# A change to a kernel

A Trainium2 kernel in raw Bass. Each change is traced through the code before it is run; then its result is given, and at the end why.

## The inputs

From the reference program:

~~~python
kernel_name = 'mk_macaron_d1_jaxref_r4_f59096'
_drawn_inputs = setup_inputs
def setup_inputs(seed: int=0):
    np.random.seed(seed)
    _w = jnp.asarray
    def _L0_attn_setup():
        import jax, jax.numpy as jnp
        import numpy as np
        B, S, D = (2, 512, 512)
        HQ = 16
        DH = D // HQ
        key = jax.random.key(seed)
        ks = jax.random.split(key, 9)
        sd = 1.0 / np.sqrt(D)
        return {'x': jax.random.normal(ks[0], (B, S, D), jnp.float32), 'Wq': jax.random.normal(ks[1], (D, D), jnp.float32) * sd, 'bq': jnp.zeros((D,), jnp.float32), 'Wk': jax.random.normal(ks[2], (D, DH), jnp.float32) * sd, 'bk': jnp.zeros((DH,), jnp.float32), 'Wv': jax.random.normal(ks[3], (D, DH), jnp.float32) * sd, 'bv': jnp.zeros((DH,), jnp.float32), 'Wo': jax.random.normal(ks[4], (D, D), jnp.float32) * sd, 'bo': jnp.zeros((D,), jnp.float32)}
    _L0_attn_in = _L0_attn_setup()
    def _L0_ffn_setup():
        import jax, jax.numpy as jnp
        import numpy as np
        TOPK = 6
        CAP = 256
        ROUTE_SCALE = 1.0
        key = jax.random.key(seed)
        k = jax.random.split(key, 6)
        B, T, C = (2, 512, 512)
        E, H, HS = (64, 64, 128)
        std = 0.01
        return {'x': jax.random.normal(k[0], (B, T, C), jnp.float32), 'w_gate': jax.random.normal(k[1], (C, E), jnp.float32) * std, 'w_shared_up': jax.random.normal(k[2], (C, 2 * HS), jnp.float32) * std, 'w_shared_down': jax.random.normal(k[3], (HS, C), jnp.float32) * std, 'w_up': jax.random.normal(k[4], (E, C, 2 * H), jnp.float32) * std, 'w_down': jax.random.normal(k[5], (E, H, C), jnp.float32) * std}
    _L0_ffn_in = _L0_ffn_setup()
    _d = {'L0_attn_x': _L0_attn_in['x'], 'L0_attn_Wq': _L0_attn_in['Wq'], 'L0_attn_bq': _L0_attn_in['bq'], 'L0_attn_Wk': _L0_attn_in['Wk'], 'L0_attn_bk': _L0_attn_in['bk'], 'L0_attn_Wv': _L0_attn_in['Wv'], 'L0_attn_bv': _L0_attn_in['bv'], 'L0_attn_Wo': _L0_attn_in['Wo'], 'L0_attn_bo': _L0_attn_in['bo'], 'L0_ffn_w_gate': _L0_ffn_in['w_gate'], 'L0_ffn_w_shared_up': _L0_ffn_in['w_shared_up'], 'L0_ffn_w_shared_down': _L0_ffn_in['w_shared_down'], 'L0_ffn_w_up': _L0_ffn_in['w_up'], 'L0_ffn_w_down': _L0_ffn_in['w_down']}
    _x0 = _d['L0_attn_x']
    _d['L0_attn_x'] = jax.random.normal(jax.random.fold_in(jax.random.key(seed), 1), (2, 2048, 512), dtype=_x0.dtype)
    del _x0
    return _d
def setup_inputs(seed=0):
    import zlib
    import numpy as np
    out = dict(_drawn_inputs(seed))
    spreads = {'L0_attn_bq': (0.0, 0.8),
     'L0_attn_bk': (0.0, 0.8),
     'L0_attn_bv': (0.0, 0.1),
     'L0_attn_bo': (0.0, 0.1)}
    factors = {'L0_ffn_w_gate': 8.0,
     'L0_ffn_w_shared_up': 8.0,
     'L0_ffn_w_shared_down': 8.0,
     'L0_ffn_w_up': 8.0,
     'L0_ffn_w_down': 8.0}
    for name, (base, spread) in spreads.items():
        noise = np.random.default_rng([zlib.crc32(name.encode()), seed]).standard_normal(out[name].shape)
        drawn = base * np.exp(spread * noise) if base else spread * noise
        out[name] = jnp.asarray(drawn.astype(out[name].dtype))
    for name, factor in factors.items():
        out[name] = (out[name] * factor).astype(out[name].dtype)
    return out
~~~

## The kernel

This version passes the check below. Parts that the changes do not touch are left out, as marked.

~~~python
from contextlib import ExitStack
import concourse.bass as bass
from concourse import mybir
F32 = mybir.dt.float32
F32R = mybir.dt.float32r
BF16 = mybir.dt.bfloat16
U32 = mybir.dt.uint32
ALU = mybir.AluOpType
ACT = mybir.ActivationFunctionType
X = mybir.AxisListType.X
P = 128
B, S, C = 2, 2048, 512
N = B * S
NT = N // P
CK = C // P
E, H, HS = 64, 64, 128
TOPK, CAP = 6, 256
# ... lines 18 to 20 left out
TURN = 4
NTURN = NT // TURN
DH, HQ = 32, 16
HG = 4
QT = 512
STEPS = S // P
CHUNKS = N // QT
GPC = HQ // HG
GROUPS = CHUNKS * GPC
A = 32
def begin(eng, *sems):
    for s in sems:
        eng.sem_inc(s, A)
class Memory:
    def __init__(self, nc, ctx, tag):
        self.nc, self.ctx, self.tag, self.made = nc, ctx, tag, []
    def sb(self, name, shape, dt=F32):
        return self.ctx.enter_context(self.nc.sbuf_tensor(f"{self.tag}_{name}", shape, dt))
    def ps(self, name, shape, dt=F32):
        return self.ctx.enter_context(self.nc.psum_tensor(f"{self.tag}_{name}", shape, dt))
    def sem(self, name):
        self.made.append(self.nc.alloc_semaphore(f"{self.tag}_{name}"))
        return self.made[-1]
# ... lines 44 to 51 left out
        "ident": m.sb("ident", [P, P]),
# ... lines 53 to 61 left out
        "pool_on": m.sem("pool_on"),
# ... lines 63 to 83 left out
            pool.sem_inc(k["pool_on"], 1)
# ... lines 85 to 89 left out
            pool.sem_inc(k["pool_on"], 1)
    return k
def route(nc, tag, k, wts, x_d, xn_d, sums, copy_x):
    w_gate, w_su, w_sd = wts
    RING = 4 * TURN
    x_view = x_d.rearrange("(i t p) c -> i p t c", t=TURN, p=P)
    row_view = xn_d[0:N, :].rearrange("(i t p) c -> i p t c", t=TURN, p=P)
    with ExitStack() as ctx:
# ... lines 98 to 108 left out
        xT = m.sb("xT", [P, 4, CK, P])
# ... lines 110 to 122 left out
        own = m.sb("own", [P, TURN, E])
# ... lines 124 to 127 left out
        slots_f = m.sb("slots", [P, CAP])
        free = m.sb("free", [P, E, HALVES])
        pT = m.ps("pT", [P, 2, CK, P])
# ... lines 131 to 134 left out
        s_w = m.sem("w")
# ... lines 136 to 138 left out
        s_ve = m.sem("ve")
        s_rs = m.sem("rs")
        s_xn = m.sem("xn")
        s_tr = m.sem("tr")
        s_xT = m.sem("xT")
# ... lines 144 to 161 left out
        with nc.Block() as block:
# ... lines 163 to 197 left out
            def _(pool):
# ... lines 199 to 202 left out
                    pool.sem_inc(k["pool_on"], 1)
                    pool.wait_ge(s_xn, A + t - 1)
                    pool.sem_inc(k["pool_on"], 1)
                    pool.tensor_tensor(rstd[:, t % 2:t % 2 + 1], ve[:, t % 2:t % 2 + 1], k["half"][:, :], ALU.pow
                                       ).then_inc(s_rs, 1)
                def one_hots(t):
                    i, j = t // TURN, t % TURN
                    pool.wait_ge(s_pd, A + i + 1)
                    pool.sem_inc(k["pool_on"], 1)
                    pool.wait_ge(s_oh, A + t - 1)
                    pool.sem_inc(k["pool_on"], 1)
                    for q in range(TOPK):
                        ins = pool.tensor_scalar(hot[:, t % 2, q, :], k["place"][:, :], pos[i % 2][:, j, q:q + 1],
# ... lines 216 to 223 left out
            def _(pe):
                begin(pe, s_tr, s_up, s_dn, s_pos, s_oh)
                def transposes(t):
                    pe.wait_ge(s_xn, A + t + 1)
                    pe.wait_ge(s_xT, A + t - 1)
                    for c in range(CK):
                        ins = pe.transpose(pT[:, t % 2, c, :], xn[:, t % RING, c * P:(c + 1) * P], k["ident"][:, :])
                    ins.then_inc(s_tr, 1)
                def products(t):
                    pe.wait_ge(s_xT, A + t + 1)
                    pe.wait_ge(s_hs, A + t - 1)
                    h = t % 2
                    for c in range(CK):
                        pe.matmul(pU[:, h, 2 * HS:2 * HS + E], xT[:, t % 4, c, :], wg[:, c, :], start=c == 0,
                                  stop=c == CK - 1)
                    for o in (0, HS):
                        for c in range(CK):
                            ins = pe.matmul(pU[:, h, o:o + P], wsu[:, c, o:o + HS], xT[:, t % 4, c, :],
                                            start=c == 0, stop=c == CK - 1)
                    ins.then_inc(s_up, 1)
# ... lines 244 to 247 left out
                def positions(i):
                    pe.wait_ge(s_mask, A + i + 1)
                    pe.wait_ge(s_pd, A + i)
                    for j in range(TURN):
# ... lines 252 to 255 left out
                        ins = pe.matmul(o, k["ones"][:, :], cum[:, :], start=False, stop=True)
                    ins.then_inc(s_pos, 1)
                def enter(t):
                    i, j = t // TURN, t % TURN
                    pe.wait_ge(s_hot, A + t + 1)
                    for q in range(TOPK):
                        o = q % 2 * E
                        ins = pe.matmul(pTab[o:o + E, 0:CAP], eq[i % 2][:, j, q, :], hot[:, t % 2, q, :],
# ... lines 264 to 279 left out
                for h in range(HALVES):
                    for e in range(2):
                        ins = pe.matmul(pP[:, h * E:(h + 1) * E], slots_f[:, h * P:(h + 1) * P],
# ... lines 283 to 311 left out
            def _(dve):
# ... lines 313 to 343 left out
                def select(i):
# ... lines 345 to 351 left out
                    dve.tensor_reduce(wsum[:, :], v8[:, :, 0:TOPK], X, ALU.add).then_inc(s_sel, 1)
# ... lines 353 to 361 left out
                def picks(i):
# ... lines 363 to 369 left out
                    dve.tensor_tensor(own[:, :, :], sc[i % 3][:, :, :], mask[:, :, :], ALU.mult).then_inc(s_sel, 1)
                    with nc.allow_low_precision(reason="counts up to 32 are exact in bfloat16"):
                        dve.tensor_reduce(msum[:, :], mask[:, :, :].rearrange("p j e -> p e j"), X,
                                          ALU.add).then_inc(s_sel, 1)
# ... lines 374 to 377 left out
                def place(i):
                    base = A + 1 + i * 16
                    dve.wait_ge(s_pos, A + i + 1)
                    dve.tensor_tensor(
                        eqp[:, :, :, :], eq[i % 2][:, :, :, :],
                        pP[:, 0:TURN * E].rearrange("p (j e) -> p j e", e=E).unsqueeze(2)
                        .to_broadcast([P, TURN, TOPK, E]), ALU.mult).then_inc(s_sel, 1)
                    dve.wait_ge(s_sel, base + 14)
                    dve.tensor_tensor(cum[:, :], cum[:, :], msum[:, :], ALU.add).then_inc(s_sel, 1)
                    dve.wait_ge(s_sel, base + 15)
                    dve.wait_ge(s_hot, A + (i - 1) * TURN)
                    dve.tensor_reduce(pos[i % 2][:, :, :], eqp[:, :, :, :], X, ALU.add).then_inc(s_pd, 1)
# ... lines 390 to 412 left out
                dve.wait_ge(s_oh, A + NT)
# ... lines 414 to 422 left out
def experts(nc, tag, k, w_up, w_down, xn_d, sums):
    PAIRS = E // 2
    Q = 2 * HALVES
    RING = 4
    up_view = w_up.rearrange("(g a) (p c) h -> g p a c h", a=2, p=P)
    down_view = w_down.rearrange("(g a) h c -> g (a h) c", a=2)
    with ExitStack() as ctx:
# ... lines 430 to 433 left out
        xT = [m.sb(f"xT{b}", [P, CK, 2, CAP]) for b in range(2)]
# ... lines 435 to 438 left out
        pT = m.ps("pT", [P, 2, 512])
# ... lines 440 to 442 left out
        s_w = m.sems("w", 2)
        s_wd = m.sems("wd", 2)
        s_add = m.sems("add", 2)
# ... lines 446 to 457 left out
        with nc.Block() as block:
            @block.sync
            def _(sp):
                begin(sp, *s_w, *s_wd)
                for e in range(PAIRS):
                    sp.wait_ge(s_up, A + e - 1)
                    for a in range(2):
                        sp.dma_start(wup[e % 2][:, a, :, :], up_view[e, :, a, :, :]).then_inc(s_w[e % 2], 16)
                    sp.wait_ge(s_dn[1], A + (e - 1) * HALVES)
                    sp.dma_start(wdn[e % 2][:, :], down_view[e, :, :]).then_inc(s_wd[e % 2], 16)
                for b in range(2):
                    sp.wait_ge(s_w[b], A + 32 * PAIRS // 2)
                    sp.wait_ge(s_wd[b], A + 16 * PAIRS // 2)
            @block.gpsimd
            def _(pool):
                def gather(e):
                    if e >= RING:
                        pool.wait_ge(s_ea, A + (e - RING + 1) * HALVES)
                        pool.sem_inc(k["pool_on"], 1)
                        pool.wait_ge(s_ed, A + (e - RING + 1) * HALVES)
                        pool.sem_inc(k["pool_on"], 1)
# ... lines 479 to 484 left out
                def add_rows(e):
                    for a in range(2):
# ... lines 487 to 490 left out
                        pool.sem_inc(k["pool_on"], 1)
                        if e > 0:
                            pool.wait_ge(s_add[a], e * (16 * HALVES))
                            pool.sem_inc(k["pool_on"], 1)
                        for h in range(HALVES):
                            pool.indirect_dma_start(
                                sums[a], bass.IndirectOffsetOnAxis(ap=k["table"][:, 2 * e + a, h:h + 1], axis=0),
                                res[e % 2][:, a, h, :], None, compute_op=ALU.add, bounds_check=N + P - 1,
                                oob_is_err=True).then_inc(s_add[a], 16)
# ... lines 500 to 504 left out
                for a in range(2):
                    pool.wait_ge(s_add[a], PAIRS * (16 * HALVES))
                    pool.sem_inc(k["pool_on"], 1)
            @block.tensor
            def _(pe):
                begin(pe, s_tr, s_up, *s_dn)
                def gathered(e):
                    pe.wait_ge(s_g[e % RING], (e // RING + 1) * (16 * Q))
                    for a in range(2):
                        for half in range(2):
# ... lines 515 to 518 left out
                            for c in (2 * half, 2 * half + 1):
                                for h in range(HALVES):
                                    o = (c % 2) * CAP + h * P
                                    t = pe.transpose(pT[:, half, o:o + P],
                                                     rows[e % RING][:, a * HALVES + h, c:C:CK],
                                                     k["ident"][:, :])
                            t.then_inc(s_tr, 1)
                def up(e):
                    b = e % 2
                    pe.wait_ge(s_w[b], A + (e // 2 + 1) * 32)
# ... lines 529 to 531 left out
                    for v in range(2):
                        for c in range(CK):
                            for a in range(2):
                                t = pe.matmul(pU[b][a * H:(a + 1) * H, v, :], wup[b][:, a, c, v * H:(v + 1) * H],
                                              xT[b][:, c, a, :], start=c == 0, stop=c == CK - 1)
                    t.then_inc(s_up, 1)
                def down(e):
# ... lines 539 to 541 left out
                    for h in range(HALVES):
                        pe.wait_ge(s_ea, A + (e - 1) * HALVES + (h + 1))
                        pe.wait_ge(s_ed, A + (e - 1) * HALVES + (h + 1))
                        for a in range(2):
                            own = slice(a * H, (a + 1) * H)
                            pe.matmul(pD[:, h, a, :], hid[b][own, h * P:(h + 1) * P], wdn[b][own, :],
# ... lines 548 to 556 left out
            def _(act):
                begin(act, s_ca, s_sg, s_ea)
                def gathered(e, a):
                    act.wait_ge(s_tr, A + e * 4 + (2 * a + 1))
                    act.wait_ge(s_up, A + e - 1)
                    act.activation(xT[e % 2][:, 0:2, a, :], pT[:, 0, :].rearrange("p (c n) -> p c n", c=2),
                                   ACT.Copy).then_inc(s_ca, 1)
# ... lines 564 to 567 left out
                def weighted(e):
                    if e > 1:
                        act.wait_ge(s_add[0], (e - 1) * (16 * HALVES))
                    act.wait_ge(s_g[e % RING], (e // RING + 1) * (16 * Q))
                    for h in range(HALVES):
                        act.wait_ge(s_dn[0], A + e * HALVES + (h + 1))
                        act.activation(res[e % 2][:, 0, h, :], pD[:, h, 0, :], ACT.Copy,
                                       scale=rows[e % RING][:, h, C + 2 * e:C + 2 * e + 1]).then_inc(s_ea, 1)
# ... lines 576 to 584 left out
            def _(dve):
                begin(dve, s_cd, s_gs, s_hid, s_ed)
                def gathered(e, a):
                    dve.wait_ge(s_tr, A + e * 4 + (2 * a + 2))
                    dve.wait_ge(s_up, A + e - 1)
                    dve.tensor_copy(xT[e % 2][:, 2:4, a, :], pT[:, 1, :].rearrange("p (c n) -> p c n", c=2)
# ... lines 591 to 597 left out
                def weighted(e):
                    if e > 1:
                        dve.wait_ge(s_add[1], (e - 1) * (16 * HALVES))
                    dve.wait_ge(s_g[e % RING], (e // RING + 1) * (16 * Q))
                    for h in range(HALVES):
                        dve.wait_ge(s_dn[1], A + e * HALVES + (h + 1))
                        dve.tensor_scalar(res[e % 2][:, 1, h, :], pD[:, h, 1, :],
                                          rows[e % RING][:, HALVES + h, C + 2 * e + 1:C + 2 * e + 2], None, ALU.mult
# ... lines 606 to 616 left out
def combine(nc, tag, sums, out):
    with ExitStack() as ctx:
        m = Memory(nc, ctx, tag)
        RING = 3
        got = [[m.sb(f"got{b}{a}", [P, TURN, C]) for a in range(2)] for b in range(RING)]
        s_g = m.sems("g", RING)
        s_add = m.sem("add")
        s_out = m.sems("out", RING)
        out_view = out.rearrange("b (i p) c -> p (b i) c", p=P)
        with nc.Block() as block:
            @block.vector
            def _(dve):
                begin(dve, s_add)
                for i in range(NTURN):
                    b = i % RING
                    dve.wait_ge(s_g[b], A + (i // RING + 1) * 32)
                    dve.tensor_tensor(got[b][0][:, :, :], got[b][0][:, :, :], got[b][1][:, :, :], ALU.add
                                      ).then_inc(s_add, 1)
            @block.sync
            def _(sp):
                begin(sp, *s_out, *s_g)
                def load(i):
                    b = i % RING
                    sp.wait_ge(s_out[b], A + i // RING * 16)
                    for a in range(2):
                        src = sums[a][i * (TURN * P):(i + 1) * (TURN * P), :].rearrange("(t p) c -> p t c", p=P)
                        sp.dma_start(got[b][a][:, :, :], src).then_inc(s_g[b], 16)
                def store(i):
                    sp.wait_ge(s_add, A + i + 1)
                    sp.dma_start(out_view[:, i * TURN:(i + 1) * TURN, :], got[i % RING][0][:, :, :]
                                 ).then_inc(s_out[i % RING], 16)
                for i in range(RING):
                    load(i)
                for i in range(NTURN):
                    store(i)
                    if i + RING < NTURN:
                        load(i + RING)
                for b in range(RING):
                    sp.wait_ge(s_out[b], A + 16 * len(range(b, NTURN, RING)))
def project(nc, tag, k, w, q_d, kT, v_sb, sums, xb_d):
    wq, bq, wk, bk, wv, bv, wo, bo = w
    NORM = 3
    RING = 4
    scale = float(DH) ** -0.5
# ... lines 661 to 680 stand in the diff
        k32 = m.sb("k32", [P, QT])
# ... lines 682 to 688 stand in the diff
        s_g = m.sems("g", RING)
        s_xo = m.sems("xo", RING)
        s_add = m.sem("add")
        s_st = m.sem("st")
        s_ve = m.sem("ve")
        s_rs = m.sem("rs")
# ... lines 695 to 704 stand in the diff
        s_vb = m.sem("vb")
        s_kh = m.sem("kh")
        s_kl = m.sem("kl")
        s_q = m.sems("q", 2)
        q_view = q_d.rearrange("(c g l p) n -> c g l p n", c=CHUNKS, g=GPC, l=2)
        def slots(slot, extra=1):
            for t in range(NT + extra * TURN):
                slot(t, t // TURN, t % TURN, t // TURN % 2)
        def comes(t):
            return 0 <= t < NT
        with nc.Block() as block:
            @block.sync
            def _(sp):
# ... lines 718 to 730 stand in the diff
                        src = sums[a][i * (TURN * P):(i + 1) * (TURN * P), :].rearrange("(t p) c -> p t c", p=P)
                        sp.dma_start(got[i % RING][a][:, :, :], src).then_inc(s_g[i % RING], 16)
                def store_x(i):
                    sp.wait_ge(s_xb, A + (i + 1) * TURN)
                    dst = xb_d[i * (TURN * P):(i + 1) * (TURN * P), :].rearrange("(t p) c -> p t c", p=P)
                    sp.dma_start(dst, got[i % RING][0][:, :, :]).then_inc(s_xo[i % RING], 16)
                def store_q(c):
                    for g in range(GPC):
                        sp.wait_ge(s_hi, A + c * GPC + (g + 1))
                        sp.dma_start(q_view[c, g, 0, :, :], qhi[g % 2][:, :].bitcast(F32)).then_inc(s_q[g % 2], 16)
                        sp.wait_ge(s_lo, A + c * GPC + (g + 1))
                        sp.dma_start(q_view[c, g, 1, :, :], qlo[g % 2][:, :].bitcast(F32)).then_inc(s_q[g % 2], 16)
                for i in range(3):
                    load(i)
                for i in range(NTURN):
                    if i + 3 < NTURN:
                        load(i + 3)
                    if i > 0:
                        store_q(i - 1)
                    store_x(i)
                store_q(NTURN - 1)
                for b in range(RING):
                    sp.wait_ge(s_xo[b], A + 16 * NTURN // RING)
                for b in range(2):
# ... lines 755 to 761 stand in the diff
                    pool.tensor_tensor(rstd[:, n:n + 1], ve[:, n:n + 1], k["half"][:, 0:1], ALU.pow
                                       ).then_inc(s_rs, 1)
# ... lines 764 to 812 stand in the diff
                    act.activation(q32[g % 2][:, :], pQ[:, g % 2, :], ACT.Identity, scale=scale,
                                   bias=bqs[:, g:g + 1]).then_inc(s_q32, 1)
                    act.wait_ge(s_q32, A + i * GPC + (g + 1))
                    act.wait_ge(s_q[g % 2], A + (i * 2 + g // 2) * 32)
                    act.activation(qhi[g % 2][:, :], q32[g % 2][:, :], ACT.Copy).then_inc(s_hi, 1)
                def keys(i):
                    act.wait_ge(s_pk, A + i + 1)
                    act.activation(kT[0:3 * DH, bass.ds(i * QT, QT)], pK[0:3 * DH, :], ACT.Identity,
                                   bias=bk_sb[0:3 * DH, :]).then_inc(s_kh, 1)
# ... lines 822 to 845 stand in the diff
                    dve.wait_ge(s_g[i % RING], A + (i // RING + 1) * 32)
                    dve.tensor_tensor(x_tile(t), x_tile(t), got[i % RING][1][:, j, :], ALU.add).then_inc(s_add, 1)
                def moments(t, j):
                    dve.wait_ge(s_add, A + t + 1)
                    dve.sem_inc(k["dve_on"], 1)
                    dve.bn_stats(stats[:, j, :], x_tile(t)).then_inc(s_st, 1)
                def aggregate(t, j):
                    dve.wait_ge(s_st, A + t * 2 + 1)
                    dve.sem_inc(k["dve_on"], 1)
                    dve.bn_aggr(mv[:, j, :], stats[:, j, :]).then_inc(s_st, 1)
                def variance(t, j):
                    dve.wait_ge(s_st, A + t * 2 + 2)
                    dve.tensor_scalar(ve[:, j:j + 1], mv[:, j, 1:2], EPS, None, ALU.add).then_inc(s_ve, 1)
                def normalise(t, j):
                    dve.wait_ge(s_rs, A + t + 1)
# ... lines 861 to 878 stand in the diff
                    dve.tensor_tensor(part, k32[2 * DH:3 * DH, :], part.bitcast(F32), ALU.subtract).then_inc(s_kl, 1)
                def slot(t, i, j, b):
                    n = (j - NORM) % TURN
                    new, old, done = comes(t), comes(t - 1), comes(t - NORM)
                    if new:
                        add_sums(t, i, j)
                    if old:
                        moments(t - 1, (j - 1) % TURN)
                    if done:
# ... lines 888 to 910 stand in the diff
    with ExitStack() as ctx:
        m = Memory(nc, ctx, tag)
        kT = m.sb("kT", [P, N], F32R)
        v_sb = m.sb("v", [P, NT, DH])
        project(nc, tag + "p", k, w, q_d, kT, v_sb, sums, xb_d)
        PROBS = 4
        HALF = HG * QT // 2
        BLOCKS = S // 512
        UNITS = HG * HG
        ITEMS = UNITS * BLOCKS
        AT_HEAD = 3
        AT_STEP = (4, 5, 4, 5, 4, 5, 4, 5, 4, 4, 4, 5, 4, 4, 0, 0)
        OUT_STEPS = (4, 6, 10, 12)
        RECIPROCALS = (5, 7, 9, 11)
        wo_sb = m.sb("wo", [P, GPC, C])
        qT = [m.sb(f"qT{g}", [P, HG, QT], F32R) for g in range(GPC)]
        shift = m.sb("shift", [P, HG, HG, DH])
        mx = m.sb("mx", [P, UNITS, BLOCKS])
        prob = [m.sb(f"prob{b}", [P, HG * QT]) for b in range(PROBS)]
        pair = [m.sb(f"pair{b}", [P, HG * QT]) for b in range(2)]
        o_new = m.sb("o_new", [P, QT])
        o_n = [m.sb(f"o_n{g}", [P, QT]) for g in range(GPC)]
        d_sb = m.sb("d", [P, QT])
        xo = m.sb("xo", [P, HG, C])
        pS = m.ps("pS", [P, 3, 512])
        pO = m.ps("pO", [P, QT])
        pD = m.ps("pD", [P, QT])
        pM = m.ps("pM", [P, 3, 512])
        s_wo = m.sem("wo")
        s_q = m.sems("q", GPC)
        s_xl = m.sem("xl")
        s_xs = m.sem("xs")
        s_init = m.sem("init")
        s_sc = m.sem("sc")
        s_ex = m.sem("ex")
        s_pv = m.sem("pv")
        s_pair = m.sem("pair")
        s_sum = m.sem("sum")
        s_dc = m.sem("dc")
        s_rec = m.sem("rec")
        s_oc = m.sem("oc")
        s_on = m.sem("on")
        s_mp = m.sem("mp")
# ... lines 954 to 974 left out
        with nc.Block() as block:
            @block.sync
            def _(sp):
                begin(sp, s_wo, *s_q, s_xl, s_xs)
                view = q_d.rearrange("(c g l h d) n -> c g l d h n", c=CHUNKS, g=GPC, l=2, h=HG)
                def load(c, g):
                    for row, low in ((0, 0), (1, 1), (2, 0)):
                        src = view[bass.ds(c, 1), g, low, :, :, :].rearrange("c d h n -> (c d) h n")
                        sp.dma_start(qT[g][row * DH:(row + 1) * DH, :, :].bitcast(F32), src).then_inc(s_q[g], 16)
# ... lines 984 to 988 left out
                def load_x(c):
                    sp.dma_start(xo[:, :, :], xb_view[bass.ds(c, 1), :, :, :].rearrange("c p t n -> (c p) t n")
                                 ).then_inc(s_xl, 16)
                def store_x(c):
                    sp.wait_ge(s_mr, A + items_before(c + 1, 2))
                    sp.dma_start(xo_view[bass.ds(c, 1), :, :, :].rearrange("c p t n -> (c p) t n"), xo[:, :, :]
                                 ).then_inc(s_xs, 16)
                    sp.wait_ge(s_xs, A + 16 * (c + 1))
                def next_chunk(c):
                    for g in range(GPC):
                        sp.wait_ge(s_pv, A + (GPC * (c - 1) + (g + 1)) * STEPS)
# ... lines 1000 to 1012 left out
                for g in range(GPC):
                    sp.wait_ge(s_q[g], A + 48 * CHUNKS)
                sp.wait_ge(s_wo, A + 16)
            @block.gpsimd
            def _(pool):
                begin(pool, s_pair, s_on)
                def add_pair(G, n):
                    for f in range(2):
                        pool.wait_ge(s_ex, A + G * (STEPS * HG) + (4 * (2 * n + 1) + 2 * (f + 1)))
                        pool.sem_inc(k["pool_on"], 1)
                        if f == 0:
                            pool.wait_ge(s_sum, A + G * (STEPS // 2) + (n - 1))
                            pool.sem_inc(k["pool_on"], 1)
                        part = slice(f * HALF, (f + 1) * HALF)
                        pool.tensor_tensor(pair[n % 2][:, part], prob[2 * n % PROBS][:, part],
                                           prob[(2 * n + 1) % PROBS][:, part], ALU.add).then_inc(s_pair, 1)
                def normalise(c, g):
                    G = GPC * c + g
                    pool.wait_ge(s_oc, A + G + 1)
                    pool.sem_inc(k["pool_on"], 1)
                    pool.wait_ge(s_rec, A + (G + 1) * 4)
                    pool.sem_inc(k["pool_on"], 1)
                    if g == 0 and not (isinstance(c, int) and c == 0):
                        pool.wait_ge(s_mr, A + items_before(c, 2))
                        pool.sem_inc(k["pool_on"], 1)
# ... lines 1038 to 1049 left out
            def _(act):
                begin(act, s_ex, s_dc, s_sha)
                def exponential(G, t, h):
                    act.wait_ge(s_sc, A + G * (STEPS * HG) + (4 * t + h + 1))
                    if h == 0:
                        act.wait_ge(s_pv, A + G * STEPS + (t - PROBS + 1))
                        act.wait_ge(s_pair, A + G * STEPS + 2 * ((t - PROBS) // 2 + 1))
                    at = (HG * t + h) % 3
                    act.activation(prob[t % PROBS][:, h * QT:(h + 1) * QT], pS[:, at, :], ACT.Exp).then_inc(s_ex, 1)
                def copy_shift(G, g, h):
                    if h == 2:
                        act.wait_ge(s_x, A + G + 1)
                    act.activation(qT[g][3 * DH:4 * DH, h, :], pM[h * DH:(h + 1) * DH, 2, :], ACT.Copy
                                   ).then_inc(s_sha, 1)
                def copy_d(G):
                    act.wait_ge(s_sum, A + (G + 1) * (STEPS // 2))
                    act.wait_ge(s_on, A + G)
                    act.activation(d_sb[:, :], pD[:, :], ACT.Copy).then_inc(s_dc, 1)
                def body(c, batch):
                    for g in range(GPC):
                        G = GPC * c + g
# ... lines 1071 to 1088 left out
            def _(pe):
# ... lines 1090 to 1113 left out
                def output(base, r, c, t):
# ... lines 1115 to 1117 left out
                    for g in range(GPC):
                        ins = pe.matmul(pM[:, r % 3, :], o_n[g][:, t * P:(t + 1) * P], wo_sb[:, g, :],
                                        start=g == 0, stop=g == GPC - 1)
                    ins.then_inc(s_mp, 1)
                def transposed_shifts(G):
                    pe.wait_ge(s_shift, A + G + 1)
                    for t in range(HG):
                        ins = pe.transpose(pM[:, 2, t * P:(t + 1) * P],
                                           shift[:, t, :, :].rearrange("p h d -> p (h d)"), k["ident"][:, :])
                    ins.then_inc(s_x, 1)
                def values(G, t, batch):
                    pe.wait_ge(s_ex, A + G * (STEPS * HG) + HG * (t + 1))
                    if t == 0:
                        pe.wait_ge(s_oc, A + G)
                    for h in range(HG):
                        ins = pe.matmul(pO[h * DH:(h + 1) * DH, :], v_sb[:, batch * STEPS + t, :],
                                        prob[t % PROBS][:, h * QT:(h + 1) * QT], start=t == 0, stop=t == STEPS - 1)
                    ins.then_inc(s_pv, 1)
                def denominators(G, n):
# ... lines 1137 to 1139 left out
                    for h in range(HG):
                        ins = pe.matmul(pD[h * DH:(h + 1) * DH, :], k["ones32"][:, :],
                                        pair[n % 2][:, h * QT:(h + 1) * QT], start=n == 0, stop=n == STEPS // 2 - 1)
                    ins.then_inc(s_sum, 1)
                def group(c, g, batch):
                    G = GPC * c + g
# ... lines 1146 to 1153 left out
                    if not last:
                        pe.wait_ge(s_q[nxt], A + 48 * (c + (2 if nxt == 0 else 1)))
# ... lines 1156 to 1185 left out
                pe.wait_ge(s_q[0], A + 48)
# ... lines 1187 to 1198 left out
            def _(dve):
# ... lines 1200 to 1204 left out
                def output(base, r, c, t):
                    dve.wait_ge(s_mp, A + base + r + 1)
                    dve.wait_ge(s_xl, A + 16 * (c + 1))
                    dve.tensor_tensor(xo[:, t, :], xo[:, t, :], pM[:, r % 3, :], ALU.add).then_inc(s_mr, 1)
                def make_shifts(G, done):
                    dve.wait_ge(s_mr, A + done)
                    whole = pM[:, 1, 0:UNITS]
                    dve.tensor_reduce(whole, mx[:, :, :], X, ALU.max, negate=True).then_inc(s_mx, 1)
# ... lines 1213 to 1230 left out
                def group(c, g):
                    G = GPC * c + g
# ... lines 1233 to 1288 left out
_OUTS = [((B, S, C), 'float32')]
def kernel(**inputs):
# ... lines 1291 to 1305 left out
    got = tuple(r.results[0][f"out_{i}_dram"] for i in range(len(_OUTS)))
    return got[0]
~~~

## The check

Each version is built for the chip and then run in the instruction-level simulator with its race detector on. The run must end, and the outputs must be finite and agree with the reference within bounds. A version can fail by a data race, a semaphore race, a deadlock, NaN or inf, wrong values, a read of memory that it has not written, or a refusal by the build. The simulator fills memory that was never written with NaN and refuses most reads of bytes that still belong to an earlier tile.

## Change 1, to the kernel above

~~~diff
--- before.py
+++ after.py
@@ -661,20 +661,25 @@
     with ExitStack() as ctx:
         m = Memory(nc, ctx, tag)
         wq_sb = m.sb("wq", [P, CK, C])
-        wk_sb = m.sb("wk", [P, CK, 3, DH])
-        wv_sb = m.sb("wv", [P, CK, DH])
+        wqh = m.sb("wqh", [P, CK, C], F32R)
+        wql = m.sb("wql", [P, CK, C], F32R)
+        wkv = m.sb("wkv", [P, CK, 4, DH])
+        wkvh = m.sb("wkvh", [P, CK, 4 * DH], F32R)
+        wkvl = m.sb("wkvl", [P, CK, 4 * DH], F32R)
         bo_sb = m.sb("bo", [P, C])
         bq_sb = m.sb("bq", [P, GPC])
         bqs = m.sb("bqs", [P, GPC])
         bk_sb = m.sb("bk", [P, 1])
-        bv_sb = m.sb("bv", [P, DH])
+        bv_sb = m.sb("bv", [P, 1])
         got = [[m.sb(f"got{b}{a}", [P, TURN, C]) for a in range(2)] for b in range(RING)]
         stats = m.sb("stats", [P, TURN, 6])
         mv = m.sb("mv", [P, TURN, 2])
         ve = m.sb("ve", [P, TURN])
         rstd = m.sb("rstd", [P, TURN])
         xn = m.sb("xn", [P, TURN, C])
-        xT = [m.sb(f"xT{b}", [P, CK, QT]) for b in range(2)]
+        xh = [m.sb(f"xh{b}", [P, CK, QT], F32R) for b in range(2)]
+        xl = [m.sb(f"xl{b}", [P, CK, QT], F32R) for b in range(2)]
+        vT = m.sb("vT", [P, QT])
         q32 = [m.sb(f"q32{b}", [P, QT]) for b in range(2)]
         qhi = [m.sb(f"qhi{b}", [P, QT], F32R) for b in range(2)]
         qlo = [m.sb(f"qlo{b}", [P, QT], F32R) for b in range(2)]
@@ -682,7 +687,7 @@
         pT = m.ps("pT", [P, 2, CK, P])
         pQ = m.ps("pQ", [P, 2, QT])
         pK = m.ps("pK", [P, QT])
-        pV = m.ps("pV", [P, 2, 512])
+        pV = m.ps("pV", [P, TURN, DH])
         s_w = m.sem("w")
         s_one = m.sem("one")
         s_bq = m.sem("bq")
@@ -695,10 +700,14 @@
         s_xn = m.sem("xn")
         s_xb = m.sem("xb")
         s_tr = m.sem("tr")
-        s_xT = m.sem("xT")
+        s_wh = m.sem("wh")
+        s_wl = m.sem("wl")
+        s_xh = m.sem("xh")
+        s_xl = m.sem("xl")
         s_pq = m.sem("pq")
         s_pv = m.sem("pv")
         s_pk = m.sem("pk")
+        s_vT = m.sem("vT")
         s_q32 = m.sem("q32")
         s_hi = m.sem("hi")
         s_lo = m.sem("lo")
@@ -718,13 +727,13 @@
                 begin(sp, s_w, *s_q, *s_g, *s_xo)
                 sp.dma_start(wq_sb[:, :, :], wq.rearrange("(k p) n -> p k n", p=P)).then_inc(s_w, 16)
                 for r in range(3):
-                    sp.dma_start(wk_sb[:, :, r, :], wk.rearrange("(k p) n -> p k n", p=P)).then_inc(s_w, 16)
+                    sp.dma_start(wkv[:, :, r, :], wk.rearrange("(k p) n -> p k n", p=P)).then_inc(s_w, 16)
                     sp.dma_start(bk_sb[r * DH:(r + 1) * DH, :], bk.rearrange("(n a) -> n a", a=1)).then_inc(s_w, 16)
-                sp.dma_start(wv_sb[:, :, :], wv.rearrange("(k p) n -> p k n", p=P)).then_inc(s_w, 16)
+                sp.dma_start(wkv[:, :, 3, :], wv.rearrange("(k p) n -> p k n", p=P)).then_inc(s_w, 16)
                 for g in range(GPC):
                     sp.dma_start(bq_sb[:, g:g + 1], bq[g * P:(g + 1) * P].rearrange("(n a) -> n a", a=1)).then_inc(s_w, 16)
                 sp.dma_start(bo_sb[:, :], bo.rearrange("(a n) -> a n", a=1).to_broadcast([P, C])).then_inc(s_w, 16)
-                sp.dma_start(bv_sb[:, :], bv.rearrange("(a n) -> a n", a=1).to_broadcast([P, DH])).then_inc(s_w, 16)
+                sp.dma_start(bv_sb[3 * DH:4 * DH, :], bv.rearrange("(n a) -> n a", a=1)).then_inc(s_w, 16)
                 def load(i):
                     sp.wait_ge(s_xo[i % RING], A + i // RING * 16)
                     for a in range(2):
@@ -755,7 +764,19 @@
                     sp.wait_ge(s_q[b], A + 32 * GROUPS // 2)
             @block.gpsimd
             def _(pool):
-                begin(pool, s_rs)
+                begin(pool, s_rs, s_xb, s_lo)
+                def output_bias(t):
+                    pool.wait_ge(s_xn, A + t + 1)
+                    pool.sem_inc(k["pool_on"], 1)
+                    tile = got[t // TURN % RING][0][:, t % TURN, :]
+                    pool.tensor_tensor(tile, tile, bo_sb[:, :], ALU.add).then_inc(s_xb, 1)
+                def query_low(i, g):
+                    pool.wait_ge(s_hi, A + i * GPC + (g + 1))
+                    pool.sem_inc(k["pool_on"], 1)
+                    pool.wait_ge(s_q[g % 2], A + (i * 2 + g // 2) * 32)
+                    pool.sem_inc(k["pool_on"], 1)
+                    pool.tensor_tensor(qlo[g % 2][:, :], q32[g % 2][:, :], qhi[g % 2][:, :].bitcast(F32),
+                                       ALU.subtract).then_inc(s_lo, 1)
                 def rsqrt(t, n):
                     pool.wait_ge(s_ve, A + t + 1)
                     pool.sem_inc(k["pool_on"], 1)
@@ -764,49 +785,58 @@
                 def slot(t, i, j, b):
                     if comes(t - NORM):
                         rsqrt(t - NORM, (j - NORM) % TURN)
-                slots(slot)
+                    if comes(t - NORM - 1):
+                        output_bias(t - NORM - 1)
+                    if comes(t - 2 * TURN):
+                        query_low(i - 2, j)
+                pool.wait_ge(s_w, A + 14 * 16)
+                pool.sem_inc(k["pool_on"], 1)
+                slots(slot, 2)
             @block.tensor
             def _(pe):
                 begin(pe, s_tr, s_pq, s_pv, s_pk)
                 def transposes(t, j):
                     pe.wait_ge(s_xn, A + t + 1)
-                    pe.wait_ge(s_xT, A + t - 1)
+                    pe.wait_ge(s_xl, A + t - 1)
                     for c in range(CK):
                         ins = pe.transpose(pT[:, j % 2, c, :], xn[:, j, c * P:(c + 1) * P], k["ident"][:, :])
                     ins.then_inc(s_tr, 1)
+                def products(out, high, low, b):
+                    for c in range(CK):
+                        pe.matmul(out, high[:, c, :], xh[b][:, c, :], start=c == 0, stop=False)
+                        pe.matmul(out, high[:, c, :], xl[b][:, c, :], start=False, stop=False)
+                        ins = pe.matmul(out, low[:, c, :], xh[b][:, c, :], start=False, stop=c == CK - 1)
+                    return ins
                 def queries(i, g, b):
-                    if g == 0:
-                        pe.wait_ge(s_xT, A + (i + 1) * TURN)
                     pe.wait_ge(s_q32, A + i * GPC + (g - 1))
-                    for c in range(CK):
-                        ins = pe.matmul(pQ[:, g % 2, :], wq_sb[:, c, g * P:(g + 1) * P], xT[b][:, c, :],
-                                        start=c == 0, stop=c == CK - 1)
-                    ins.then_inc(s_pq, 1)
-                def values(t, j, b):
-                    pe.wait_ge(s_vb, A + t - 1)
-                    for c in range(CK):
-                        ins = pe.matmul(pV[:, j % 2, 0:DH], xT[b][:, c, j * P:(j + 1) * P], wv_sb[:, c, :],
-                                        start=c == 0, stop=c == CK - 1)
+                    own = slice(g * P, (g + 1) * P)
+                    products(pQ[:, g % 2, :], wqh[:, :, own], wql[:, :, own], b).then_inc(s_pq, 1)
+                def keys(i, b):
+                    pe.wait_ge(s_xl, A + (i + 1) * TURN)
+                    pe.wait_ge(s_kh, A + i * 2)
+                    pe.wait_ge(s_vT, A + i)
+                    products(pK[:, :], wkvh, wkvl, b).then_inc(s_pk, 1)
+                def values(i):
+                    pe.wait_ge(s_vT, A + i + 1)
+                    pe.wait_ge(s_vb, A + i)
+                    for j in range(TURN):
+                        ins = pe.transpose(pV[:, j, :], vT[0:DH, j * P:(j + 1) * P], k["ident"][0:DH, 0:DH])
                     ins.then_inc(s_pv, 1)
-                def keys(i, b):
-                    pe.wait_ge(s_kh, A + i * 2)
-                    for c in range(CK):
-                        ins = pe.matmul(pK[0:3 * DH, :], wk_sb[:, c, :, :].rearrange("p r d -> p (r d)"),
-                                        xT[b][:, c, :], start=c == 0, stop=c == CK - 1)
-                    ins.then_inc(s_pk, 1)
                 def slot(t, i, j, b):
                     if comes(t):
                         transposes(t, j)
                     if comes(t - TURN):
+                        if j == 0:
+                            keys(i - 1, 1 - b)
                         queries(i - 1, j, 1 - b)
-                        values(t - TURN, j, 1 - b)
-                        if j == TURN - 1:
-                            keys(i - 1, 1 - b)
-                pe.wait_ge(s_w, A + 14 * 16)
+                        if j == 2:
+                            values(i - 1)
+                pe.wait_ge(s_wh, A + 2)
+                pe.wait_ge(s_wl, A + 2)
                 slots(slot)
             @block.scalar
             def _(act):
-                begin(act, s_xT, s_q32, s_hi, s_kh, s_bq)
+                begin(act, s_wh, s_xh, s_q32, s_hi, s_kh, s_vT, s_bq)
                 def queries(i, g):
                     act.wait_ge(s_pq, A + i * GPC + (g + 1))
                     act.wait_ge(s_lo, A + i * GPC + (g - 1))
@@ -822,24 +852,30 @@
                     act.wait_ge(s_kl, A + i)
                     act.activation(k32[2 * DH:3 * DH, :], pK[2 * DH:3 * DH, :], ACT.Identity,
                                    bias=bk_sb[2 * DH:3 * DH, :]).then_inc(s_kh, 1)
+                    act.wait_ge(s_pv, A + i)
+                    act.activation(vT[0:DH, :], pK[3 * DH:4 * DH, :], ACT.Identity, bias=bv_sb[3 * DH:4 * DH, :]
+                                   ).then_inc(s_vT, 1)
                 def slot(t, i, j, b):
                     if comes(t):
                         act.wait_ge(s_tr, A + t + 1)
                         if j == 0:
-                            act.wait_ge(s_pk, A + i - 1)
-                        act.activation(xT[b][:, :, j * P:(j + 1) * P], pT[:, j % 2, :, :], ACT.Copy
-                                       ).then_inc(s_xT, 1)
+                            act.wait_ge(s_pq, A + (i - 1) * GPC)
+                        act.activation(xh[b][:, :, j * P:(j + 1) * P], pT[:, j % 2, :, :], ACT.Copy
+                                       ).then_inc(s_xh, 1)
                     if comes(t - TURN):
+                        if j == 0:
+                            keys(i - 1)
                         queries(i - 1, j)
-                        if j == TURN - 1:
-                            keys(i - 1)
                 act.wait_ge(s_w, A + 14 * 16)
+                act.activation(wkvh[:, :, :], wkv[:, :, :, :].rearrange("p c r d -> p c (r d)"), ACT.Copy
+                               ).then_inc(s_wh, 1)
+                act.activation(wqh[:, :, :], wq_sb[:, :, :], ACT.Copy).then_inc(s_wh, 1)
                 act.activation(bqs[:, :], bq_sb[:, :], ACT.Copy, scale=scale).then_inc(s_bq, 1)
                 act.wait_ge(s_bq, A + 1)
                 slots(slot)
             @block.vector
             def _(dve):
-                begin(dve, s_add, s_st, s_ve, s_xn, s_xb, s_vb, s_lo, s_kl, s_one)
+                begin(dve, s_add, s_st, s_ve, s_xn, s_vb, s_wl, s_xl, s_kl, s_one)
                 def x_tile(t):
                     return got[t // TURN % RING][0][:, t % TURN, :]
                 def add_sums(t, i, j):
@@ -861,18 +897,16 @@
                     dve.wait_ge(s_tr, A + t - TURN + 1)
                     dve.tensor_scalar(xn[:, j, :], x_tile(t), mv[:, j, 0:1], rstd[:, j:j + 1],
                                       ALU.subtract, ALU.mult).then_inc(s_xn, 1)
-                def output_bias(t):
-                    dve.wait_ge(s_xn, A + t + 1)
-                    dve.tensor_tensor(x_tile(t), x_tile(t), bo_sb[:, :], ALU.add).then_inc(s_xb, 1)
-                def query_low(i, g):
-                    dve.wait_ge(s_hi, A + i * GPC + (g + 1))
-                    dve.wait_ge(s_q[g % 2], A + (i * 2 + g // 2) * 32)
-                    dve.tensor_tensor(qlo[g % 2][:, :], q32[g % 2][:, :], qhi[g % 2][:, :].bitcast(F32),
-                                      ALU.subtract).then_inc(s_lo, 1)
-                def values(t, j):
-                    dve.wait_ge(s_pv, A + t + 1)
-                    dve.tensor_tensor(v_sb[:, bass.ds(t, 1), :].rearrange("p a d -> p (a d)"),
-                                      pV[:, j % 2, 0:DH], bv_sb[:, :], ALU.add).then_inc(s_vb, 1)
+                def split(t, i, j, b):
+                    dve.wait_ge(s_xh, A + t + 1)
+                    if j == 0:
+                        dve.wait_ge(s_pq, A + (i - 1) * GPC)
+                    own = slice(j * P, (j + 1) * P)
+                    dve.tensor_tensor(xl[b][:, :, own], pT[:, j % 2, :, :], xh[b][:, :, own].bitcast(F32), ALU.subtract
+                                      ).then_inc(s_xl, 1)
+                def values(i):
+                    dve.wait_ge(s_pv, A + i + 1)
+                    dve.tensor_copy(v_sb[:, i * TURN:(i + 1) * TURN, :], pV[:, :, :]).then_inc(s_vb, 1)
                 def key_low(i):
                     dve.wait_ge(s_kh, A + i * 2 + 2)
                     part = kT[2 * DH:3 * DH, bass.ds(i * QT, QT)]
@@ -888,23 +922,24 @@
                         normalise(t - NORM, n)
                     if old:
                         aggregate(t - 1, (j - 1) % TURN)
-                    if comes(t - 2 * TURN):
-                        values(t - 2 * TURN, j)
-                    if comes(t - 2 * TURN):
-                        query_low(i - 2, j)
+                    if comes(t - TURN):
+                        split(t - TURN, i - 1, j, 1 - b)
                     if old:
                         variance(t - 1, (j - 1) % TURN)
-                    if done:
-                        output_bias(t - NORM)
-                    if j == TURN - 1 and comes(t - 2 * TURN):
+                    if j == 1 and comes(t - 2 * TURN):
                         key_low(i - 2)
+                    if j == 3 and comes(t - 2 * TURN):
+                        values(i - 2)
                 dve.memset(kT[3 * DH:4 * DH, :].bitcast(F32), 0.0).then_inc(s_one, 1)
                 dve.wait_ge(s_one, A + 1)
                 dve.memset(kT[3 * DH:3 * DH + 2, :].bitcast(F32), 1.0).then_inc(s_one, 1)
-                dve.wait_ge(s_w, A + 14 * 16)
+                dve.wait_ge(s_wh, A + 2)
+                for whole, high, low in ((wkv[:, :, :, :].rearrange("p c r d -> p c (r d)"), wkvh, wkvl),
+                                         (wq_sb[:, :, :], wqh, wql)):
+                    dve.tensor_tensor(low[:, :, :], whole, high[:, :, :].bitcast(F32), ALU.subtract).then_inc(s_wl, 1)
                 slots(slot, 2)
-                dve.wait_ge(s_xb, A + NT)
                 dve.wait_ge(s_kl, A + NTURN)
+                dve.wait_ge(s_vb, A + NTURN)
                 dve.wait_ge(s_one, A + 2)
 def attention(nc, tag, k, w, q_d, sums, xb_d, x_out):
     wo = w[6]
~~~

### Trace

1. The diff, hunk by hunk.
- SBUF: `wqh`, `wql`, `wkv`, `wkvh`, `wkvl`, `xh`, `xl`, `vT` arrive; `wk_sb`, `wv_sb`, `xT` go; `bv_sb` becomes [P,1].
- PSUM: `pV` becomes [P,4,32].
- Semaphores: `s_wh`, `s_wl`, `s_xh`, `s_xl`, `s_vT` arrive; `s_xT` goes.
- SP: K and V weights load into `wkv`, bv into partitions 96..127.
- Pool takes `output_bias` and `query_low`.
- PE: three F32R products per c, `keys` first at j==0, `values` as four transposes at j==2.
- ACT: `xh` copies, `vT`, high halves of the weights.
- DVE: `split`, a bulk `values`, low halves of the weights, no `output_bias` or `query_low`.

2. Space. Large SBUF items in KiB: wq trio 24, wkv trio 6, bo 2, got 64, xn 8, xh and xl 32, vT 2, q buffers 12, k32 2, which is 152; kT and v add 20, giving about 172. The Trainium skill gives about 208 usable. The printed shared buffers are about a KiB each, so the sum is not near the limit. In PSUM, pT takes banks 0-1, pQ 2-3, pK 4, and pV 512 bytes of bank 5, if allocated in order.

3. Weights. The DMAs on `s_w` number 1 + 6 + 1 + 4 + 1 + 1 = 14, matching `A + 14 * 16`. ACT waits for that, then raises `s_wh` twice. DVE reads `wkv` and `wq_sb` only after `wait_ge(s_wh, A + 2)`, so the DMA is ordered through ACT. PE waits for `s_wh` and `s_wl` at A+2. Pool reads `bo_sb` after its own `s_w` wait. Every new semaphore has a `begin`: wh, xh, vT on ACT; wl, xl on DVE; xb and lo now on Pool and gone from DVE's list.

4. Operands. Is each legal? `split` takes one PSUM input (`pT`) and one SBUF input on DVE, and each is [P,4,128]. In `output_bias` and `query_low` Pool touches only `got`, `bo_sb`, `q32`, `qhi`, `qlo`, all SBUF. Both sides of each product are F32R, written as F32R by ACT or DVE. `out` for keys is 128 rows from `4 * DH` columns. The transposes take `vT[0:32, 128 columns]` with a 32x32 identity into [128,32]. The bias `bv_sb[96:128]` starts where the input `pK[96:128]` does. Only those partitions are loaded and only those are read.

5. `pT` reuse and bank sharing. Tile t: ACT reads bank t%2 after `s_tr`, DVE reads it after `s_xh` A+t+1, and PE writes tile t+2 after `s_xl` A+t+1. The two readers are serial, and the writer follows both. No collision.

6. `xh[b]` and `xl[b]` reuse. At turn i=2, j=0, ACT and DVE wait `s_pq` A+4, which is queries(0,3). `keys(0)` stands earlier on PE, and the Trainium skill states that matmuls complete in program order. DVE's reads of the old `xh` precede `s_xl`, which keys waited for. At i=7 the value is A+24, turns 0..5. RAW: keys(i) waits `s_xl` A+4(i+1), implying `s_xh` too; queries follow on the same queue.

7. `pK`, `vT`, `pV`. keys(i) waits `s_kh` A+2i and `s_vT` A+i, covering all three ACT reads of the previous chunk. ACT writes `vT` after `s_pv` A+i, so transposes i-1 are done. PE writes `pV` after `s_vb` A+i, and DVE copies after `s_pv` A+i+1. Each buffer has both directions.

8. Removed waits. DVE's `output_bias` waited `s_xn`; was that the cover for `mv[:, j]`, which aggregate(t) rewrites after normalise(t-4) read it? aggregate(t) runs in DVE slot t+1. In slot t, split(t-4) waited `s_xh` A+t-3, which follows transposes(t-4), which followed `s_xn` of t-4. So the read is known complete. `rstd` is rewritten by rsqrt(t) after variance(t), which is later still. Closed by the chain.

9. `got` between engines. Pool adds the bias in place after `s_xn` A+t+1, when the DVE read is finished; earlier adds and moments feed that chain. SP stores after `s_xb` A+4(i+1), and the next load waits for `s_xo`. Pool's eight cores raise `s_xb` only when all are done, as the Trainium skill says of completion.

10. `q32` and `qlo`. ACT rewrites `q32[g%2]` after `s_lo` A+4i+g-1, covering Pool's group two back. Pool waits `s_hi` A+4i+g+1, then `s_q[g%2]` at a full multiple of 32. The next high store cannot issue before ACT's own wait for that multiple, so partial DMA counts cannot meet it.

11. Deadlock, ACT against Pool. ACT slot t needs query_low number t-6, Pool slot t+2. That slot needs variance(t-1) (DVE slot t), normalise(t-2) (DVE slot t+1) and `s_hi` from ACT slot t-2. DVE slot t+1 needs split(t-3), ACT slot t-3. ACT slot t needs transposes(t), hence normalise(t) at DVE slot t+3 and rsqrt(t) at Pool slot t+3; before it Pool needs only ACT slot t-2. No cycle.

12. Deadlock, PE against DVE. transposes(t) wants split(t-2), DVE slot t+2, which precedes normalise(t) at slot t+3. keys(i-1) in PE slot 4i wants split(4i-1), DVE slot 4i+3, needing ACT slot 4i-1. values(i-1) in PE slot 4i+2 wants DVE values(i-2) in slot 4i+3, which wants PE slot 4i-2. key_low(i-2) in DVE slot 4i+1 wants ACT slot 4i-4. All point backward.

13. Deadlock, SP. In loop i, store_q(i-1) wants low number 4i-1 from Pool slot 4i+7, which comes after output_bias(4i+3) and needs turn i+1 at most. load(i+3) has gone by then, and its own wait is for store_x(i-1). `s_q` for that Pool step concerns chunk i-1, group 1, already being stored. Closed.

14. Ends. PE and ACT run to slot 35: keys(7), queries(7,3), values(7). Pool and DVE run to 39: query_low(7,3), key_low(7) at 37, values(7) at 39. SP waits for all `s_q` and `s_xo`; DVE waits `s_kl` and `s_vb` at A+8. Nothing trails.

15. Values. hi·hi + hi·lo + lo·hi leaves out only lo·lo. One `start` per bank group, at c=0. V is x·Wv + bv and the transpose returns tokens to partitions; `v_sb` rows 4i..4i+3 match `pV` j. What could remain is a small numerical shift touching expert selection; the check bounds are not printed.

16. Weighing. No fault was met. The riskiest new access is DVE's `split` reading `pT` beside ACT and PE, closed by `pe.wait_ge(s_xl, A + t - 1)` with `dve.wait_ge(s_xh, A + t + 1)`. The forecast is a pass, with residual doubt on precision and an F32R output on Pool.

Verdict before the run: it passes the check (chance of passing: 84 in 100).

### Result

The version passed the check. It also gave the right result on a Trainium2 chip.

## Why change 1 passed

A near version deadlocked:

~~~text
DeadlockException: Deadlock detected!
simulate(): machine quiescent with 5 timeline(s) still parked — deadlock:
  Core 0: DVE waits for ACT, ACT waits for PE, PE waits for DVE.
  The program has branches, so an instruction said to be still to come may never run.
  Core 0: DVE is stuck at I-8727 (EventSemaphore, just before kernel.py:905): attentionp_xh (Sem123) is 32 and must be >= 33. ACT I-8397 (Activation, kernel.py:863) would add 1, but comes 1 instruction after I-8396, where ACT is stuck; 31 more instructions would add to it.
[cut]
~~~

From that version to this one:

~~~diff
--- before.py
+++ after.py
@@ -788,6 +788,6 @@
                     if comes(t - NORM - 1):
                         output_bias(t - NORM - 1)
-                    if comes(t - TURN - 1):
-                        query_low((t - TURN - 1) // TURN, (j - 1) % TURN)
+                    if comes(t - 2 * TURN):
+                        query_low(i - 2, j)
                 pool.wait_ge(s_w, A + 14 * 16)
                 pool.sem_inc(k["pool_on"], 1)
@@ -923,12 +923,12 @@
                     if old:
                         aggregate(t - 1, (j - 1) % TURN)
-                    if new:
-                        split(t, i, j, b)
+                    if comes(t - TURN):
+                        split(t - TURN, i - 1, j, 1 - b)
                     if old:
                         variance(t - 1, (j - 1) % TURN)
-                    if j == 1 and comes(t - TURN):
-                        key_low(i - 1)
-                    if j == 3 and comes(t - TURN):
-                        values(i - 1)
+                    if j == 1 and comes(t - 2 * TURN):
+                        key_low(i - 2)
+                    if j == 3 and comes(t - 2 * TURN):
+                        values(i - 2)
                 dve.memset(kT[3 * DH:4 * DH, :].bitcast(F32), 0.0).then_inc(s_one, 1)
                 dve.wait_ge(s_one, A + 1)
@@ -938,5 +938,5 @@
                                          (wq_sb[:, :, :], wqh, wql)):
                     dve.tensor_tensor(low[:, :, :], whole, high[:, :, :].bitcast(F32), ALU.subtract).then_inc(s_wl, 1)
-                slots(slot)
+                slots(slot, 2)
                 dve.wait_ge(s_kl, A + NTURN)
                 dve.wait_ge(s_vb, A + NTURN)
~~~

The change could most easily have broken in where DVE calls `split` within its own queue. `normalise(t)` runs in DVE slot t+3, because NORM is 3. `split(t)` waits for `dve.wait_ge(s_xh, A + t + 1)`. ACT adds that only after `act.wait_ge(s_tr, A + t + 1)`, and PE starts `transposes(t)` only after `pe.wait_ge(s_xn, A + t + 1)`, which `normalise(t)` raises.

The near version called `split(t, i, j, b)` under `if new:`, in slot t. In slot 0, DVE therefore waits for 33 before it can reach `normalise(0)` in slot 3. The message shows this: `attentionp_xh` "is 32 and must be >= 33", and "DVE waits for ACT, ACT waits for PE, PE waits for DVE". It does not print the semaphores on which ACT and PE wait; they are likely `s_tr` and `s_xn`.

The passing version runs `split(t - TURN, i - 1, j, 1 - b)`. In slot 4 it takes tile 0, whose normalise was issued in slot 3. `slots(slot, 2)` supplies the slots 36 to 39 needed by the later `key_low(i - 2)` and `values(i - 2)`.

The deciding rule is in the code: one engine's waits hold back everything behind them in its queue, so a consumer must not stand ahead of the instruction that its own input needs. The message confirms it.

The trace in hindsight. The forecast was right. Steps 11 and 12 decided it: ACT slot t needs `normalise(t)` in DVE slot t+3, and before that DVE needs splits only up to t-2 (slot t+2). Step 12 is false where it says "All point backward": PE slot 4i+2 waits on DVE slot 4i+3, a higher number; that wait closes because the DVE copy wants PE slot 4i-2 and the split of tile 4i-1, ahead of it in the DVE queue, wants PE slot 4i-1. The `keys(i-1)` wait, from PE slot 4i to DVE slot 4i+3, points forward too. Step 2 says "printed shared buffers are about a KiB each"; the only printed shape, `ident`, is 512 bytes, and the others are left out. Its PSUM bank placement is a guess. Its 152 and 172 KiB and step 3's 14 loads recount correctly. The result settles the open doubts on precision and on the F32R output from Pool.

To carry over. When a software-pipelined stage is moved or added on an engine, find the slot in which that same engine issues the stage's indirect input, and check that the new wait stands after it, starting with tile 0.
